# A change to a kernel

A Trainium2 kernel in raw Bass. Each change is traced through the code before it is run; then its result is given, and at the end why.

## The inputs

From the reference program:

~~~python
kernel_name = 'mk_gnn_ffn_d1_gnn_r32_bd2e38'
~~~

The reference program's inputs, by name, type and shape:

~~~text
x: float32 [3125, 256]
src: int32 [53125]
dst: int32 [53125]
L0_gnn_w: float32 [1]
L0_gnn_W1: float32 [64, 256]
L0_gnn_W2: float32 [32, 64]
L0_gnn_W3: float32 [256, 32]
L0_ffn_gamma: float32 [256]
L0_ffn_beta: float32 [256]
L0_ffn_Wr: float32 [256, 8]
L0_ffn_br: float32 [8]
L0_ffn_W1: float32 [8, 256, 512]
L0_ffn_b1: float32 [8, 512]
L0_ffn_W2: float32 [8, 512, 256]
L0_ffn_b2: float32 [8, 256]
~~~

## The kernel

This version passes the check below. Parts that the changes do not touch are left out, as marked.

~~~python
from contextlib import ExitStack
import concourse.bass as bass
from concourse import mybir
from concourse.alu_op_type import AluOpType as ALU
F32 = mybir.dt.float32
BF16 = mybir.dt.bfloat16
F16 = mybir.dt.float16
I32 = mybir.dt.int32
ACT = mybir.ActivationFunctionType
AX = mybir.AxisListType
P = 128
N = 3125
E = 53125
D = 256
T = 125
NT = N // T
G = 5
NG = NT // G
F1, F2 = 64, 32
EC = E // T
WD = 5
NQ = T // WD
NW = NT * NQ
CH = P
WC = WD * NT
WC2 = WC + 1
WB = 8
NBUF = 3
NC = -(-NQ // WB)
MAX_ROUNDS = -(-E // CH)
NX = 8
DW = D + 2
H = 512
KD, KH = D // P, H // P
NB = (2 * N + NX * (P - 1)) // P
MIN_QUADS = -(-(-(-2 * N // P)) // 4)
MAX_QUADS = NB // 4
EPS = 1e-5
MAGIC = 12582912.0
MAGIC_P = MAGIC * P
MAGIC_4P = MAGIC * 4 * P
HALF_RANGE = 2048
NO_EDGE = -2.0e5
BIG = 3.0e38
def build(nc, x, src, dst, gnn_w, gW1, gW2, gW3, gamma, beta, Wr, br, W1, b1, W2, b2, out):
    ctx = ExitStack()
    with ctx:
        def sb(name, shape, dt, where=ctx, align=32):
            return where.enter_context(nc.sbuf_tensor(name, shape, dt, align_bytes=align))
        def sem(name):
            return ctx.enter_context(nc.semaphore(name))
        def ds(start, size):
            return bass.DynSlice(start, size)
        kl_dram = nc.dram_tensor("edge_key_lo", [E + CH, 2], F32, kind="Internal").ap()
        tok_dram = nc.dram_tensor("token_rows", [T + N, DW], F32, kind="Internal").ap()
        res = sb("res", [T, NT, D], F32, align=512)
        z = sb("z", [T, NT, F1], F32)
        ident = sb("ident", [P, P], F32)
        iota = sb("iota", [P, P], F32)
        count_up = sb("count_up", [P, P], BF16)
        part = sb("part", [P, 1], F32)
        later = sb("later", [P, P], BF16)
        ones16 = sb("ones16", [P, P], BF16)
        ones = sb("ones", [P, P], F32)
        eps = sb("eps", [P, 1], F32)
        eps2 = sb("eps2", [P, 1], F32)
        zeros16 = sb("zeros16", [1, 512], BF16)
        idle16 = sb("idle16", [P, 512], BF16)
# ... lines 69 to 93 left out
        psum = ctx.enter_context(nc.psum_tensor("psum", [P, 8, 512], F32))
        acc = psum[:, 0:4, :].rearrange("p b c -> p (b c)")
        L = {n: sem("load_" + n) for n in ("dst", "src", "nextrow", "small", "few", "experts")}
        x_in = [sem(f"load_x{g}") for g in range(NG)]
        c_pool, c_dve, c_pe = sem("const_pool"), sem("const_dve"), sem("const_pe")
# ... lines 99 to 104 left out
        start_dve, start_pe, size_dve, size_pe = sem("start_dve"), sem("start_pe"), sem("size_dve"), sem("size_pe")
        idx_ready, got_key = sem("idx_ready"), sem("got_key")
        rounds_ready = sem("rounds_ready")
        gW1_centred, var_ready, std_ready, rstd_ready = sem("gW1_centred"), sem("var_ready"), sem("std_ready"), sem("rstd_ready")
        xT_psum, xT_sb, z_psum, z_sb = sem("xT_psum"), sem("xT_sb"), sem("z_psum"), sem("z_sb")
        res_sum, zhi, zrest, zmid, zsplit = sem("res_sum"), sem("zhi"), sem("zrest"), sem("zmid"), sem("zsplit")
        keyT_psum, keyT_sb = sem("keyT_psum"), sem("keyT_sb")
        onehots, win_psum, win_sb = sem("onehots"), sem("win_psum"), sem("win_sb")
        at_in, applied, cts_pad = [[sem(f"at_in{i}_{k}") for k in range(2)] for i in range(NBUF)], sem("applied"), sem("cts_pad")
        y_ready, yT_psum, yT_sb = sem("y_ready"), sem("yT_psum"), sem("yT_sb")
        h2_psum, h2_sb, h3_psum = sem("h2_psum"), sem("h2_sb"), sem("h3_psum")
        tok_var, tok_std, tok_scale, tok_norm = sem("tok_var"), sem("tok_std"), sem("tok_scale"), sem("tok_norm")
        h3_used = sem("h3_used")
        res_stored, wgt_exp, wgt_ready = sem("res_stored"), sem("wgt_exp"), sem("wgt_ready")
        tok_stored, tokT_psum, tokT_sb = sem("tok_stored"), sem("tokT_psum"), sem("tokT_sb")
        wr_ready, bias_psum, logit_psum = sem("wr_ready"), sem("bias_psum"), sem("logit_psum")
        bias_sb, logit_sb = sem("bias_sb"), sem("logit_sb")
        r_dve, r_pe = sem("r_dve"), sem("r_pe")
        pair_oh, pair_mm = sem("pair_oh"), sem("pair_mm")
        spare_ready, spare_pe, sidx_ready = sem("spare_ready"), sem("spare_pe"), sem("sidx_ready")
        ranked_ready, link_plan, plan_ready = sem("ranked_ready"), sem("link_plan"), sem("plan_ready")
        blk_oh, pair_act, blocks_ready = sem("blk_oh"), sem("pair_act"), sem("blocks_ready")
        lanes_ready, owns_ready, spare_scaled = sem("lanes_ready"), sem("owns_ready"), sem("spare_scaled")
        slots_ready, index_ready, may_scatter = sem("slots_ready"), sem("index_ready"), sem("may_scatter")
        xg_in = [sem(f"xg_in{i}") for i in range(4)]
        xgT_psum, xgT_sb, up_psum, up_sb = sem("xgT_psum"), sem("xgT_sb"), sem("up_psum"), sem("up_sb")
        w1_copied, gelu_sb = sem("w1_copied"), sem("gelu_sb")
        down_psum, biased, down_sb = sem("down_psum"), sem("biased"), sem("down_sb")
        w_masked, w_ready = sem("w_masked"), sem("w_ready")
        scattered = [sem(f"scattered{i}") for i in range(4)]
        early = ExitStack()
        b1_rows = sb("b1_rows", [NX * KH, P], F32, early)
        key_thr = sb("key_thr", [P, NW], F32, early)
        start_f = sb("start_f", [T, NG + 1], F32, early)
        start_i = sb("start_i", [T, NG], I32, early)
        gath = sb("gath", [T, NG, CH, 2], F32, early, align=512)
        keyT = sb("keyT", [P, 2, NW, 2], BF16, early)
        stats = sb("stats", [T, NT, 6], F32, early)
        mv = sb("mv", [T, NT, 2], F32, early)
        std = sb("std", [T, NT], F32, early)
        rstd = sb("rstd", [T, NT], F32, early)
        scale = sb("scale", [T, 2, NT], F32, early)
        xT = sb("xT", [P, 2, 3, 2 * KD * T], F32, early)
        zres = sb("zres", [T, NT, F1], F32, early)
        z3 = sb("z3", [T, NT, 3, F1], BF16, early)
        gW1_sb = sb("gW1_sb", [F1, D], F32, early)
        gW2_sb = sb("gW2_sb", [F2, F1], F32, early)
        gW3_sb = sb("gW3_sb", [P, 2, F2], F32, early)
        at = sb("at", [P, NBUF, NT, P], BF16, early, align=512)
        prep = ExitStack()
        edge_i = sb("edge_i", [T, 2, EC], I32, prep, align=512)
# ... lines 156 to 177 left out
        cts = sb("cts", [P, NBUF, NT, P], BF16, early, align=512)
        early.close()
        lt = ExitStack()
        w1_sb = sb("w1_sb", [P, NX, KD, H], F32, lt, align=512)
# ... lines 182 to 236 left out
        def chain(eng, s):
            st = {"base": 0, "n": 0}
            def done(ins):
                st["n"] += 1
                ins.then_inc(s, 1)
            def settle():
                eng.wait_ge(s, st["base"] + st["n"])
            def start(base):
                st["base"], st["n"] = base, 0
            return done, settle, start, st
        def spread(eng, to, from_, s):
            for p0, p1 in ((0, 112), (112, T)):
                eng.dma_start(to[p0:p1], from_[p0:p1]).then_inc(s, 16)
        def load_x(eng, g):
            spread(eng, res[:, g * G:(g + 1) * G, :], x_t[:, g * G:(g + 1) * G, :], x_in[g])
        PAIRS = ((0, 2), (2, 4), (4, 5))
        Z_BANK = (7, 0, 1, 2, 4)
        FILLED = [len(range(i, NT, NBUF)) for i in range(NBUF)]
        SHARES = ((0, 6), (6, 12), (12, 18), (18, NT))
        H3 = (6, 7, 0)
        TURN = (1, 2)
        ALL_BUT_LAST = NT - G
        halves = ((0, 3), (3, 5))
        SET = 5
        def at_count(r, i, par, half=1):
            return at_in[par][half], (r * FILLED[par] + i + 1) * 16
        PARTS = ((0, 12), (12, NT))
        PAIR_STEPS = ((0, 0, NT), (1, 0, 13), (1, 13, NT))
        def bank_of(c):
            return 4 + 2 * (c % 2)
# ... lines 267 to 269 left out
        block = ctx.enter_context(nc.Block())
        def later_tiles(eng, body):
            with eng.Fori(0, (NT - 4) // NBUF) as i:
                for par in range(NBUF):
                    body(NBUF * i + NBUF + par, i + 1, par)
            body(NT - 1, (NT - 1) // NBUF, (NT - 1) % NBUF)
        def middle_quads(eng):
            return eng.value_load(quads_i[0:1, 0:1], min_val=MIN_QUADS - 3, max_val=MAX_QUADS - 3)
        def all_blocks(eng, middle, body):
            for b in range(8):
                body(b, b % 4, b // 4, False)
            with eng.Fori(2, middle + 2) as i:
                for j in range(4):
                    body(4 * i + j, j, i, False)
            for j in range(4):
                body(4 * (middle + 2) + j, j, middle + 2, True)
        def static(b):
            return isinstance(b, int)
        @block.sync
        def _(sp):
# ... lines 290 to 310 left out
            with sp.Fori(0, n_rounds) as r:
                def turn(kt, i, par, first=False):
                    sp.wait_ge(win_sb, r * NT * NC + (kt + 1) * NC)
                    sp.nop(nofuse=True)
                    sp.wait_ge(applied, SET + r * NT + (0 if first else kt - 2))
                    sp.nop(nofuse=True)
                    for half, (h0, h1) in enumerate(PARTS):
                        sp.dma_start_transpose(at[:, par, h0:h1, :], cts[:, par, h0:h1, :].rearrange(
                            "p h d -> p (h d)")).then_inc(at_in[par][half], 16)
                for kt in range(NBUF):
                    turn(kt, 0, kt, True)
                later_tiles(sp, turn)
            sp.wait_ge(got_key, (n_rounds + 1) * 16 * NG)
            sp.nop(nofuse=True)
            sp.wait_ge(y_ready, 1)
            sp.dma_start(w1_sb[:].rearrange("p e k h -> p (e k) h"),
                         W1.rearrange("e (k p) h -> p (e k) h", p=P)).then_inc(L["experts"], 16)
            sp.dma_start(w2_sb[:].rearrange("p e k h -> p (e k) h"),
                         W2.rearrange("e (k p) h -> p (e k) h", p=P)).then_inc(L["experts"], 16)
            sp.dma_start(b2_sb[:], b2.rearrange("(a e) h -> a e h", a=1).broadcast_to([P, NX, D])).then_inc(L["experts"], 16)
            for g in range(NG):
                sp.wait_ge(h3_used, (g + 1) * len(H3))
                spread(sp, out_t[:, g * G:(g + 1) * G, :], res[:, g * G:(g + 1) * G, :], res_stored)
            sp.dma_start(tok_dram[0:T, :], zero_rows[:]).then_inc(tok_stored, 16)
            for g in range(NG):
                sp.wait_ge(tok_norm, (g + 1) * G)
                sp.wait_ge(wgt_ready, 1 if g < NG - 1 else 2)
                spread(sp, tok_t[:, g * G:(g + 1) * G, :], tok[:, g * G:(g + 1) * G, :], tok_stored)
            def let_scatter(b, j, i, last):
                if not (static(b) and b < 1):
                    rows_of = sp.value_load(landed[0:1, ds(b, 1)], min_val=16, max_val=16 * (MAX_QUADS + 1))
                    sp.wait_ge(scattered[(j - 1) % 4], rows_of)
                    sp.nop(nofuse=True)
                if not (static(b) and b < 2):
                    sp.wait_ge(scattered[(j - 2) % 4], 16 * (i + 1 if j >= 2 else i))
                sp.nop(nofuse=True).then_inc(may_scatter, 1)
            sp.wait_ge(sidx_ready, 1)
# ... lines 348 to 352 left out
        def _(pool):
# ... lines 354 to 391 left out
            def gather_edges():
                for g in range(NG):
                    pool.indirect_dma_start(out=gath[:, g, :, :].rearrange("p c k -> p (c k)"), out_offset=None,
                                            in_=kl_dram,
                                            in_offset=bass.IndirectOffsetOnAxis(ap=start_i[:, g:g + 1], axis=0)
                                            ).then_inc(got_key, 16)
# ... lines 398 to 402 left out
            with pool.Fori(0, n_rounds) as r:
                pool.wait_ge(idx_ready, r + 2)
                pool.wait_ge(keyT_psum, (r + 1) * 4)
                pool.wait_ge(applied, SET + r * NT + NT)
                pool.nop(nofuse=True)
                gather_edges()
            def gather_block(b, j, index):
                pool.indirect_dma_start(out=xg[:, j, :], out_offset=None, in_=tok_dram,
                                        in_offset=bass.IndirectOffsetOnAxis(ap=index, axis=0)
                                        ).then_inc(xg_in[j], 16)
            def scatter_block(b, j):
                pool.wait_ge(down_sb, b + 1)
                pool.wait_ge(may_scatter, b + 1)
                pool.nop(nofuse=True)
                pool.indirect_dma_start(out=out, out_offset=bass.IndirectOffsetOnAxis(ap=move[:, (j + 2) % 4, 1:2], axis=0),
                                        in_=yb[:, j, :], in_offset=None, compute_op=ALU.add).then_inc(scattered[j], 16)
            def block(b, j, i, last):
                pool.wait_ge(index_ready, b + 1)
                pool.nop(nofuse=True)
                if not last:
                    gather_block(b + 4, j, move[:, j, 0:1])
                if not (static(b) and b < 2):
                    scatter_block(b - 2, (j - 2) % 4)
# ... lines 426 to 481 left out
        def _(act):
# ... lines 483 to 485 left out
            act.wait_ge(L["src"], 32)
            act.activation(hi_f[:], edge_i[:, 1, :], ACT.Identity, bias=hi_bias[0:T, 0:1], scale=1.0 / T).then_inc(hi_got, 1)
            for k in (1, 2):
                act.wait_ge(hi_got, k)
                act.activation(hi_f[:], hi_f[:], ACT.Identity, bias=hi_bias[0:T, k:k + 1]).then_inc(hi_got, 1)
            act.wait_ge(c_pe, 1)
            act.copy(gW1T[:].rearrange("p k f -> p (k f)"), psum[:, 7, 0:2 * F1]).then_inc(c_act, 1)
            act.copy(gW2T[:], psum[0:F1, 7, 2 * F1:2 * F1 + F2]).then_inc(c_act, 1)
            act.wait_ge(c_more, 2)
            act.copy(gW3T[0:F2, :], psum[0:F2, 7, 160:160 + D]).then_inc(c_act, 1)
            act.copy(b1T[:].rearrange("p e c -> p (e c)"), psum[:, 7, 416:416 + NX * KH]).then_inc(c_act, 1)
            def copy_xT(g):
                if g >= 2:
                    act.wait_ge(z_psum, g - 1)
                for i, (t0, t1) in enumerate(PAIRS):
                    n, k = (t1 - t0) * KD * T, g * len(PAIRS) + i
                    act.wait_ge(xT_psum, k + 1)
                    act.copy(xT[:, g % 2, i, 0:n], psum[:, 5 + k % 2, 0:n]).then_inc(xT_sb, 1)
            def deviation(g):
                act.wait_ge(var_ready, g + 1)
                act.activation(std[:, g * G:(g + 1) * G], mv[:, g * G:(g + 1) * G, 1], ACT.Sqrt,
                               bias=eps[0:T, :]).then_inc(std_ready, 1)
            def scale_z(g):
                grp = slice(g * G, (g + 1) * G)
                act.wait_ge(z_psum, g + 1)
                act.wait_ge(rstd_ready, g + 1)
                for i, t in enumerate(range(g * G, (g + 1) * G)):
                    act.activation(z[:, t, :], psum[0:T, Z_BANK[g], i * F1:(i + 1) * F1], ACT.Copy,
                                   scale=rstd[:, t:t + 1]).then_inc(z_sb, 1)
                act.wait_ge(z_sb, (g + 1) * G)
                act.copy(z3[:, grp, 0, :], z[:, grp, :]).then_inc(zhi, 1)
            def copy_mid(g):
                act.wait_ge(zrest, g + 1)
                act.copy(z3[:, g * G:(g + 1) * G, 1, :], zres[:, g * G:(g + 1) * G, :]).then_inc(zmid, 1)
            for g in range(NG + 2):
                if g < NG:
# ... lines 522 to 529 left out
            with act.Fori(0, n_rounds) as r:
                for i, (w0, w1) in enumerate(((0, 4 * T), (4 * T, NW))):
                    act.wait_ge(keyT_psum, r * 4 + 2 + i + 1)
                    act.copy(keyT[:, 1, w0:w1, :], psum[:, 6 + i, 0:w1 - w0].unsqueeze(2).broadcast_to(
                        [P, w1 - w0, 2])).then_inc(keyT_sb, 1)
                def window(kt, par, c):
                    nw = min(WB, NQ - c * WB)
                    nb, wb = (2, WB // 2) if nw == WB else (1, nw)
                    bank = bank_of(c)
                    act.wait_ge(win_psum, 1 + r * NT * NC + kt * NC + c + 1)
                    d0 = c * WB * WD
                    act.copy(cts[:, par, :, d0:d0 + nw * WD].rearrange("p h (b d) -> p b h d", b=nb),
                             psum[:, bank:bank + nb, 0:wb * WC].rearrange("p b (d h) -> p b h d", h=NT)).then_inc(win_sb, 1)
                def tile(kt, i, par):
                    for half in range(2):
                        act.wait_ge(*at_count(r, i - 1, par, half))
                    for c in range(NC):
                        window(kt, par, c)
                for kt in range(NBUF):
                    for c in range(NC):
                        window(kt, kt, c)
                later_tiles(act, tile)
                for par in range(NBUF):
                    for half in range(2):
                        act.wait_ge(*at_count(r, FILLED[par] - 1, par, half))
            def relu_y(g):
                for h, (t0, t1) in enumerate(halves):
                    act.wait_ge(yT_psum, g * 2 + h + 1)
                    act.activation(y1T[:, t0:t1, :].rearrange("p t n -> p (t n)"), psum[0:F1, 4 + h, 0:(t1 - t0) * T],
                                   ACT.Relu).then_inc(yT_sb, 1)
            def relu_h2(g):
                for h, (t0, t1) in enumerate(halves):
                    act.wait_ge(h2_psum, g * 2 + h + 1)
                    act.activation(h2T[0:F2, t0:t1, :].rearrange("p t n -> p (t n)"), psum[0:F2, 4 + h, 0:(t1 - t0) * T],
                                   ACT.Relu).then_inc(h2_sb, 1)
            def deviation2(g):
                act.wait_ge(tok_var, g + 1)
                act.activation(std_2[:, g * G:(g + 1) * G], mv2[:, g * G:(g + 1) * G, 1], ACT.Sqrt,
                               bias=eps2[0:T, :], scale=1.0 + EPS).then_inc(tok_std, 1)
            def normalise2(g):
                act.wait_ge(tok_scale, g + 1)
                for t in range(g * G, (g + 1) * G):
                    act.activation(tok[:, t, 0:D], res[:, t, :], ACT.Identity, bias=shift2[:, t:t + 1],
                                   scale=rstd2[:, t:t + 1]).then_inc(tok_norm, 1)
            def copy_tokT(g):
                for t in range(G):
                    act.wait_ge(tokT_psum, g * G + t + 1)
                    act.copy(tokT[:, :, t, :], psum[:, TURN[(g * G + t) % len(TURN)], 0:KD * T].rearrange(
                        "p (k n) -> p k n", k=KD)).then_inc(tokT_sb, 1)
# ... lines 579 to 599 left out
            for k in range(2):
                act.wait_ge(blk_oh, k + 1)
                act.activation(oh_val[:, k, 1].rearrange("p t b -> p (t b)"), oh_val[:, k, 2].rearrange("p t b -> p (t b)"),
                               ACT.Copy, scale=part[0:T, :]).then_inc(pair_act, 1)
            act.wait_ge(L["experts"], 48)
            act.wait_ge(blocks_ready, 1)
            def copy_w1(b, j):
                e = act.value_load(ebi[0:1, ds(b, 1)], min_val=0, max_val=NX - 1)
                if not (static(b) and b < 2):
                    act.wait_ge(up_psum, b - 1)
                act.copy(w1_now[:, j % 2, :, :].rearrange("p k h -> p (k h)"),
                         w1_sb[:, ds(e, 1), :, :].rearrange("p a k h -> p (a k h)")).then_inc(w1_copied, 1)
            copy_w1(0, 0)
            act.wait_ge(owns_ready, 2)
            for t in range(2):
                act.activation(spare_val[:, t].rearrange("p e b -> p (e b)"), owns16[:].rearrange("p e b -> p (e b)"),
                               ACT.Copy, scale=tok_id[:, 1, t:t + 1]).then_inc(spare_scaled, 1)
            def block(b, j, i, last):
                if not (last and j == 3):
                    copy_w1(b + 1, j + 1)
                act.wait_ge(up_sb, b + 1)
                if not (static(b) and b < 2):
                    act.wait_ge(down_psum, b - 1)
                act.activation(hT[:, j % 2, :, :].rearrange("p k n -> p (k n)"),
                               up[:, j % 2, :, :].rearrange("p k n -> p (k n)"), ACT.Gelu).then_inc(gelu_sb, 1)
            all_blocks(act, middle_quads(act), block)
        @block.tensor
        def _(pe):
            def keep_busy(n, bank):
                for _ in range(n):
                    pe.matmul(psum[:, bank, :], idle16[:, 0:P], idle16[:], start=True, stop=True)
            def add_nothing(n):
                for _ in range(n):
                    pe.matmul(psum[:, 0, :], idle16[:, 0:P], idle16[:], start=False, stop=True, skip_group_check=True)
            pe.wait_ge(idle_ready, 1)
            pe.wait_ge(L["dst"], 32)
            keep_busy(18, 7)
            pe.wait_ge(c_dve, 1)
            pe.wait_ge(gW1_centred, 1)
            pe.wait_ge(L["small"], 64)
# ... lines 640 to 646 left out
            def turn_x_rows(g):
                pe.wait_ge(x_in[g], 32)
                for i, (t0, t1) in enumerate(PAIRS):
                    n = g * len(PAIRS) + i
                    if n >= 2:
                        pe.wait_ge(xT_sb, n - 1)
                    for t in range(t0, t1):
                        for k in range(KD):
                            c = ((t - t0) * KD + k) * T
                            last = pe.transpose(psum[:, 5 + n % 2, c:c + T], res[:, g * G + t, k * P:(k + 1) * P], ident[0:T, 0:T])
                    last.then_inc(xT_psum, 1)
            def first_layer(g):
                for i, (t0, t1) in enumerate(PAIRS):
                    pe.wait_ge(xT_sb, g * len(PAIRS) + i + 1)
                    for t in range(t0, t1):
                        for k in range(KD):
                            c = ((t - t0) * KD + k) * T
                            last = pe.matmul(psum[0:T, Z_BANK[g], t * F1:(t + 1) * F1], xT[:, g % 2, i, c:c + T], gW1T[:, k, :],
                                             start=(k == 0), stop=(k == KD - 1))
                last.then_inc(z_psum, 1)
            def crossing_rows():
                pe.wait_ge(crossing, 2)
                for g in range(NG):
                    grp = slice(g * T, (g + 1) * T)
                    pe.matmul(psum[0:T, g, 0:EC + 1], crossed[:, grp], dst16[:], start=True, stop=True)
                    pe.matmul(psum[0:T, g, EC + 1:EC + 2], passed[:, grp], one16[:], start=True, stop=True).then_inc(rows_psum, 1)
# ... lines 673 to 697 left out
            for b in range(4):
                pe.matmul(psum[:, b, :], ones16[0:1, :], zeros16[:], start=True, stop=True).then_inc(applied, 1)
            for s_ in (applied, win_psum):
                pe.matmul(psum[:, 5, :], ones16[0:1, :], zeros16[:], start=True, stop=True).then_inc(s_, 1)
# ... lines 702 to 704 left out
            with pe.Fori(0, n_rounds) as r:
# ... lines 706 to 714 left out
                add_nothing(14)
                def window(kt, par, c, early):
                    if c % 2 == 0:
                        pe.wait_ge(onehots, (r * NT + kt) * 4 + 2 + c)
                    if not early:
                        pe.wait_ge(win_sb, r * NT * NC + kt * NC + c - 1)
                    for q in range(c * WB, min((c + 1) * WB, NQ)):
                        i = q - c * WB
                        last = pe.matmul(psum[:, bank_of(c) + i // 4, (i % 4) * WC:(i % 4 + 1) * WC],
                                         oh_lo[:, par, q, :], oh_col[:, par, q, 0:WC], start=True, stop=True)
                    last.then_inc(win_psum, 1)
                def apply(kt, i, par, c):
                    if c % 2 == 0:
                        pe.wait_ge(*at_count(r, i, par, c // 2))
                    for h in range(*SHARES[c]):
                        for k in range(3):
                            last = pe.matmul(acc[:, h * F1:(h + 1) * F1], at[0:T, par, h, :],
                                             z3[:, ds(kt, 1), k, :].rearrange("p a f -> p (a f)"),
                                             start=False, stop=True, skip_group_check=True)
                    if c == NC - 1:
                        last.then_inc(applied, 1)
                for kt in range(NBUF):
                    for c in range(NC):
                        window(kt, kt, c, kt == 0 and c < 2)
                        if kt >= 2:
                            apply(kt - 2, 0, kt - 2, c)
                    if kt < 2:
                        add_nothing(8)
                def tile(kt, i, par):
                    for c in range(NC):
                        window(kt, par, c, False)
                        apply(kt - 2, i if par == 2 else i - 1, (par + 1) % NBUF, c)
                later_tiles(pe, tile)
                for kt in (NT - 2, NT - 1):
                    for c in range(NC):
                        apply(kt, kt // NBUF, kt % NBUF, c)
            pe.wait_ge(L["few"], 80)
            def turn_y(g):
                pe.wait_ge(y_ready, g + 1)
                if g >= 1:
                    pe.wait_ge(h2_sb, 2 * g)
                for h, (t0, t1) in enumerate(halves):
                    for t in range(t0, t1):
                        last = pe.transpose(psum[0:F1, 4 + h, (t - t0) * T:(t - t0 + 1) * T], y1[:, g * G + t, :], ident[0:T, 0:T])
                    last.then_inc(yT_psum, 1)
            def second_layer(g):
                for h, (t0, t1) in enumerate(halves):
                    pe.wait_ge(yT_sb, g * 2 + h + 1)
                    pe.matmul(psum[0:F2, 4 + h, 0:(t1 - t0) * T], gW2T[:], y1T[:, t0:t1, :].rearrange("p t n -> p (t n)"),
                              start=True, stop=True).then_inc(h2_psum, 1)
            def third_layer(g):
                for i in range(len(H3)):
                    if g >= 1:
                        pe.wait_ge(h3_used, (g - 1) * len(H3) + i + 1)
                    if i == 0 and g < 2:
                        keep_busy(4, H3[0])
                    for t in range(2 * i, min(2 * i + 2, G)):
                        pe.wait_ge(h2_sb, g * 2 + (1 if t < 3 else 2))
                        c = (t % 2) * D
                        last = pe.matmul(psum[0:T, H3[i], c:c + D], h2T[:, t, :], gW3T[:], start=True, stop=True)
                    last.then_inc(h3_psum, 1)
            def turn_tokens(g):
                for t in range(G):
                    i = g * G + t
                    pe.wait_ge(tok_norm, i + 1)
                    if i >= len(TURN):
                        pe.wait_ge(tokT_sb, i + 1 - len(TURN))
                    for k in range(KD):
                        last = pe.transpose(psum[:, TURN[i % len(TURN)], k * T:(k + 1) * T], tok[:, i, k * P:(k + 1) * P], ident[0:T, 0:T])
                    last.then_inc(tokT_psum, 1)
            def logits(g):
                if g == 0:
                    pe.wait_ge(bias_sb, 1)
                if g == NG - 1:
                    pe.wait_ge(logit_sb, 1)
                for t in range(G):
                    pe.wait_ge(tokT_sb, g * G + t + 1)
                    c = P + (g * G + t) * NX
                    for k in range(KD):
                        last = pe.matmul(psum[0:T, 3, c:c + NX], tokT[:, k, t, :], wr_gam[:, k, :], start=(k == 0), stop=(k == KD - 1))
                last.then_inc(logit_psum, 1)
# ... lines 796 to 799 left out
            for k in range(NG + 2):
# ... lines 801 to 815 left out
                if k == NG:
                    pe.wait_ge(h3_used, NG * len(H3))
                    keep_busy(10, H3[0])
                if 0 <= k - 1 < NG:
# ... lines 820 to 840 left out
            def turn_x(b, j, i):
                pe.wait_ge(xg_in[j], 16 * (i + 1))
                if not (static(b) and b < 2):
                    pe.wait_ge(xgT_sb, b - 1)
                for k in range(KD):
                    last = pe.transpose(psum[:, 6 + j % 2, k * P:(k + 1) * P], xg[:, j, k * P:(k + 1) * P], ident[:])
                last.then_inc(xgT_psum, 1)
            def up_mm(b, j):
                pe.wait_ge(w1_copied, b + 1)
                pe.wait_ge(xgT_sb, b + 1)
                if not (static(b) and b < 2):
                    pe.wait_ge(up_sb, b - 1)
                for c in range(KH):
                    for k in range(KD):
                        last = pe.matmul(psum[:, j % 2, c * P:(c + 1) * P],
                                         w1_now[:, j % 2, k, c * P:(c + 1) * P],
                                         xgT[:, j % 2, k, :], start=(k == 0), stop=(k == KD - 1))
                last.then_inc(up_psum, 1)
            def down_mm(b, j):
                e = pe.value_load(ebi[0:1, ds(b, 1)], min_val=0, max_val=NX - 1)
                pe.wait_ge(gelu_sb, b + 1)
                if not (static(b) and b < 2):
                    pe.wait_ge(down_sb, b - 1)
                for k in range(KH):
                    last = pe.matmul(psum[:, 4 + j % 2, 0:D], hT[:, j % 2, k, :], w2_sb[:, ds(e, 1), k, :].rearrange("p a h -> p (a h)"),
                                     start=(k == 0), stop=(k == KH - 1))
                last.then_inc(down_psum, 1)
            def spare_rows():
                pe.wait_ge(spare_scaled, 2)
                pe.wait_ge(spare_ready, 1)
                for t in range(2):
                    for e in range(NX):
                        last = pe.matmul(psum[:, 2, 0:NB], oh_spare[:, t, e, :], spare_val[:, t, e, :],
                                         start=(t == 0 and e == 0), stop=(t == 1 and e == NX - 1))
                last.then_inc(spare_pe, 1)
            turn_x(0, 0, 0)
            def expert_step(b, j, i, last):
                if not (last and j == 3):
                    turn_x(b + 1, (j + 1) % 4, i if j < 3 else i + 1)
                up_mm(b, j)
                if static(b) and b == 1:
                    spare_rows()
                if not (static(b) and b < 1):
                    down_mm(b - 1, (j - 1) % 4)
# ... lines 885 to 888 left out
        def _(dve):
            done, settle, start, st = chain(dve, link_dve)
            def floor_of(out, in_, add, scale):
                done(dve.tensor_scalar(out, in_, add, scale, ALU.add, ALU.mult))
                settle()
                done(dve.tensor_scalar(out, out, 0.5, MAGIC, ALU.subtract, ALU.add))
                settle()
                done(dve.tensor_scalar(out, out, MAGIC, None, ALU.subtract))
                settle()
            dve.wait_ge(c_pool, 2)
            dve.tensor_scalar(ident[:], iota[:], part[:], None, ALU.is_equal).then_inc(c_dve, 1)
            dve.tensor_scalar(later[:], iota[:], part[:], None, ALU.is_gt).then_inc(c_dve, 1)
            done(dve.memset(one16[:], 1.0))
            done(dve.memset(dst16[:, EC:EC + 1], 1.0))
            done(dve.memset(inv[:], 0.0))
            done(dve.memset(cnt[:], 0.0))
            dve.wait_ge(c_pool, 12)
            dve.wait_ge(L["dst"], 32)
            done(dve.tensor_scalar(dst16[:, 0:EC], edge_i[:, 0, :], -float(HALF_RANGE), None, ALU.add))
            settle()
            done(dve.tensor_scalar(ends[:, 0:1], dst16[:, 0:1], float(NT), None, ALU.mult))
            done(dve.tensor_scalar(ends[:, 1:2], dst16[:, EC - 1:EC], float(NT), None, ALU.mult))
# ... lines 911 to 925 left out
            def moments(g):
                dve.wait_ge(x_in[g], 32)
                for t in range(g * G, (g + 1) * G):
                    done(dve.bn_stats(stats[:, t, :], res[:, t, :]))
                settle()
                for t in range(g * G, (g + 1) * G):
                    last = dve.bn_aggr(mv[:, t, :], stats[:, t, :])
                last.then_inc(var_ready, 1)
            def scales(g):
                dve.wait_ge(std_ready, g + 1)
                dve.reciprocal(rstd[:, g * G:(g + 1) * G], std[:, g * G:(g + 1) * G]).then_inc(rstd_ready, 1)
# ... lines 937 to 973 left out
            def rest_of_hi(g):
                grp = slice(g * G, (g + 1) * G)
                dve.wait_ge(zhi, g + 1)
                dve.tensor_tensor(zres[:, grp, :], z[:, grp, :], z3[:, grp, 0, :], ALU.subtract).then_inc(zrest, 1)
            def rest_of_mid(g):
                grp = slice(g * G, (g + 1) * G)
                dve.wait_ge(zmid, g + 1)
                dve.tensor_tensor(z3[:, grp, 2, :], zres[:, grp, :], z3[:, grp, 1, :], ALU.subtract).then_inc(zsplit, 1)
# ... lines 982 to 1014 left out
            with dve.Fori(0, n_rounds) as r:
# ... lines 1016 to 1025 left out
                dve.wait_ge(keyT_sb, (r + 1) * 4)
                def onehot(kt, par, i):
                    to, a = (oh_lo, 1) if i % 2 == 0 else (oh_col, 0)
                    n = P if i % 2 == 0 else WC2
                    q0, q1 = ((0, 2 * WB), (2 * WB, NQ))[i // 2]
                    shape = [P, q1 - q0, n // 2, 2]
                    keys = keyT[:, a, ds(kt * NQ + q0, q1 - q0), :]
                    counts = count_up[:, 0:n].rearrange("p (n w) -> p n w", w=2)
                    dve.tensor_tensor(to[:, par, q0:q1, :].rearrange("p q (n w) -> p q n w", w=2),
                                      counts.unsqueeze(1).broadcast_to(shape), keys.unsqueeze(2).broadcast_to(shape),
                                      ALU.is_equal).then_inc(onehots, 1)
                def tile(kt, i, par):
                    dve.wait_ge(win_psum, 1 + r * NT * NC + (kt - 2) * NC)
                    for k in range(4):
                        onehot(kt, par, k)
                for kt in range(NBUF):
                    for k in range(4):
                        onehot(kt, kt, k)
                later_tiles(dve, tile)
                dve.wait_ge(win_psum, 1 + (r + 1) * NT * NC)
                assert st["n"] == 1, st["n"]
            done, settle, start, st = chain(dve, link_late)
            dve.wait_ge(L["few"], 80)
            for t in range(NT):
                dve.tensor_scalar(res[:, t, :], res[:, t, :], scale[:, 0, t:t + 1], scale[:, 1, t:t + 1],
                                  ALU.mult, ALU.add).then_inc(res_sum, 1)
            dve.wait_ge(res_sum, NT)
            dve.wait_ge(applied, SET + n_rounds * NT)
            def y_group(g):
                dve.scalar_tensor_tensor(y1[:, g * G:(g + 1) * G, :].rearrange("p t f -> p (t f)"),
                                         z[:, g * G:(g + 1) * G, :].rearrange("p t f -> p (t f)"), w_sb[0:T, :],
                                         acc[0:T, g * G * F1:(g + 1) * G * F1], ALU.mult, ALU.add).then_inc(y_ready, 1)
            def residual_group(g):
                for i in range(len(H3)):
                    dve.wait_ge(h3_psum, g * len(H3) + i + 1)
                    for t in range(2 * i, min(2 * i + 2, G)):
                        c = (t % 2) * D
                        last = dve.scalar_tensor_tensor(res[:, g * G + t, :], psum[0:T, H3[i], c:c + D], 0.0,
                                                        res[:, g * G + t, :], ALU.max, ALU.add)
                    last.then_inc(h3_used, 1)
                dve.wait_ge(h3_used, (g + 1) * len(H3))
            def moments2(g):
                for t in range(g * G, (g + 1) * G):
                    done(dve.bn_stats(stats2[:, t, :], res[:, t, :]))
                settle()
                for t in range(g * G, (g + 1) * G):
                    last = dve.bn_aggr(mv2[:, t, :], stats2[:, t, :])
                last.then_inc(tok_var, 1)
            def scales2(g):
                grp = slice(g * G, (g + 1) * G)
                dve.wait_ge(tok_std, g + 1)
                done(dve.reciprocal(rstd2[:, grp], std_2[:, grp]))
                settle()
                dve.scalar_tensor_tensor(shift2[:, grp], mv2[:, grp, 0], -1.0, rstd2[:, grp], ALU.mult, ALU.mult).then_inc(tok_scale, 1)
            for g in range(NG):
                y_group(g)
            dve.wait_ge(bias_psum, 1)
            dve.tensor_tensor(br_bet[:], psum[0:T, 3, P - NX:P], br_sb[:], ALU.add).then_inc(bias_sb, 1)
            dve.wait_ge(bias_sb, 1)
            for k in range(NG + 1):
                if k >= 1:
                    scales2(k - 1)
                if k < NG:
                    residual_group(k)
                    moments2(k)
            def top_two(t0, t1):
                ts, n = slice(t0, t1), t1 - t0
                shape = [T, n, NX]
                def over_experts(v):
                    return v.unsqueeze(2).broadcast_to(shape)
                def largest(v, m, a):
                    done(dve.tensor_reduce(m, v, AX.X, ALU.max))
                    settle()
                    done(dve.tensor_tensor(rt[0][:, ts, :], v, over_experts(m), ALU.is_equal))
                    settle()
                    done(dve.tensor_tensor(rt[1][:, ts, :], rt[0][:, ts, :], ex_m8[:, ts, :], ALU.mult))
                    settle()
                    done(dve.tensor_reduce(a, rt[1][:, ts, :], AX.X, ALU.min))
                    settle()
                def chosen(k, a):
                    done(dve.tensor_tensor(mask[:, k, ts, :], ex_m8[:, ts, :], over_experts(a), ALU.is_equal))
                dve.tensor_tensor(logit[:, ts, :], psum[0:T, 3, P + t0 * NX:P + t1 * NX].rearrange("p (t e) -> p t e", e=NX),
                                  br_bet[:].unsqueeze(1).broadcast_to(shape), ALU.add).then_inc(logit_sb, 1)
                dve.wait_ge(logit_sb, 1 if t0 == 0 else 2)
                largest(logit[:, ts, :], top[:, 0, ts], top[:, 1, ts])
                chosen(0, top[:, 1, ts])
                settle()
                done(dve.scalar_tensor_tensor(rt[2][:, ts, :], mask[:, 0, ts, :], -BIG, logit[:, ts, :], ALU.mult, ALU.add))
                settle()
                largest(rt[2][:, ts, :], top[:, 2, ts], top[:, 4, ts])
                dve.tensor_tensor(top[:, 3, ts], top[:, 2, ts], top[:, 0, ts], ALU.subtract).then_inc(r_dve, 1)
                chosen(1, top[:, 4, ts])
                settle()
            def weights(t0, t1):
                ts = slice(t0, t1)
                dve.wait_ge(wgt_exp, 1 if t0 == 0 else 2)
                done(dve.tensor_scalar(top[:, 0, ts], top[:, 3, ts], 1.0, None, ALU.add))
                settle()
                done(dve.reciprocal(tok[:, ts, D], top[:, 0, ts]))
                settle()
                dve.tensor_tensor(tok[:, ts, D + 1], tok[:, ts, D], top[:, 3, ts], ALU.mult).then_inc(wgt_ready, 1)
# ... lines 1127 to 1157 left out
            def twice(v):
                return v.unsqueeze(len(v.shape)).broadcast_to(list(v.shape) + [2])
# ... lines 1160 to 1162 left out
            def over(v, n):
                return v.unsqueeze(2).broadcast_to([T, v.shape[1], n // 2, 2])
            def counts(table, nt, n):
                return table[0:T, 0:n].rearrange("p (n w) -> p n w", w=2).unsqueeze(1).broadcast_to([T, nt, n // 2, 2])
            def halves_of(v):
                return v.rearrange("p t (n w) -> p t n w", w=2)
            for k in range(2):
                dve.tensor_tensor(halves_of(oh_val[:, k, 2]), counts(count_up, NT, NB), over(pblk16[:, k], NB),
                                  ALU.is_equal).then_inc(blk_oh, 1)
            for k, t0, t1 in PAIR_STEPS:
                dve.wait_ge(blk_oh, k + 1)
                dve.tensor_tensor(halves_of(oh_val[:, k, 0, t0:t1]), halves_of(oh_val[:, k, 2, t0:t1]), over(tile16[:, t0:t1], NB),
                                  ALU.mult)
                dve.tensor_tensor(halves_of(oh_lane[:, k, t0:t1]), counts(count_down, t1 - t0, P), over(plane16[:, k, t0:t1], P),
                                  ALU.is_equal).then_inc(pair_oh, 1)
            done(dve.memset(moves[:, NB:NB + 6, 0], 0))
            done(dve.memset(moves[:, 0:6, 1], 0))
# ... lines 1180 to 1184 left out
            done(dve.tensor_scalar(quads_f[:, 0:1], ends_of[0:1, NX - 1:NX], 2.0 * P - 0.5, MAGIC_4P, ALU.add, ALU.add))
            dve.wait_ge(pair_mm, len(PAIR_STEPS))
            tile_no, node, second = (psum[:, 3, v * NB:(v + 1) * NB] for v in range(3))
            done(dve.tensor_copy(slot[:, 7, :], node))
# ... lines 1189 to 1203 left out
            def spare_onehot():
                dve.wait_ge(lanes_ready, 1)
                shape = [T, 2 * NX, P // 2, 2]
                dve.tensor_tensor(oh_spare[:].rearrange("p t e (n w) -> p (t e) n w", w=2),
                                  count_up[0:T, :].rearrange("p (n w) -> p n w", w=2).unsqueeze(1).broadcast_to(shape),
                                  spare_lane16[:].unsqueeze(2).broadcast_to(shape), ALU.is_equal).then_inc(spare_ready, 1)
# ... lines 1210 to 1226 left out
            def copy_x(b, j):
                dve.wait_ge(xgT_psum, b + 1)
                if not (static(b) and b < 2):
                    dve.wait_ge(up_psum, b - 1)
                for k in range(KD):
                    last = dve.tensor_scalar(xgT[:, j % 2, k, :], psum[:, 6 + j % 2, k * P:(k + 1) * P], gamT[:, k:k + 1],
                                             betT[:, k:k + 1], ALU.mult, ALU.add)
                last.then_inc(xgT_sb, 1)
            def next_moves(b, j):
                dve.tensor_copy(move[:, j, :], moves[:, ds(b + 4, 1), :].rearrange("p a k -> p (a k)")).then_inc(index_ready, 1)
            def mask_weights(b, j):
                if not (static(b) and b < 4):
                    dve.wait_ge(down_sb, b - 3)
                dve.tensor_tensor(w_pair[:, j, :], xg[:, j, D:DW], which[:, ds(b, 1), :].rearrange("p a k -> p (a k)"),
                                  ALU.mult).then_inc(w_masked, 1)
            def row_weight(b, j):
                dve.wait_ge(w_masked, b + 1)
                dve.tensor_tensor(w_row[:, j:j + 1], w_pair[:, j, 0:1], w_pair[:, j, 1:2], ALU.add).then_inc(w_ready, 1)
            def add_b1(b, j):
                e = dve.value_load(ebi[0:1, ds(b, 1)], min_val=0, max_val=NX - 1)
                dve.wait_ge(up_psum, b + 1)
                if not (static(b) and b < 2):
                    dve.wait_ge(gelu_sb, b - 1)
                dve.tensor_tensor(up[:, j % 2, :, :], psum[:, j % 2, :].rearrange("p (c n) -> p c n", n=P),
                                  b1T[:, ds(e, 1), :].rearrange("p a c -> p (a c)").unsqueeze(2).broadcast_to([P, KH, P]),
                                  ALU.add).then_inc(up_sb, 1)
            def add_b2(b, j, i):
                e = dve.value_load(ebi[0:1, ds(b, 1)], min_val=0, max_val=NX - 1)
                dve.wait_ge(down_psum, b + 1)
                if not (static(b) and b < 4):
                    dve.wait_ge(scattered[j], 16 * i)
                dve.tensor_tensor(yb[:, j, :], psum[:, 4 + j % 2, 0:D], b2_sb[:, ds(e, 1), :].rearrange("p a h -> p (a h)"),
                                  ALU.add).then_inc(biased, 1)
                dve.wait_ge(w_ready, b + 1)
                dve.wait_ge(biased, b + 1)
                dve.tensor_scalar(yb[:, j, :], yb[:, j, :], w_row[:, j:j + 1], None, ALU.mult).then_inc(down_sb, 1)
# ... lines 1263 to 1284 left out
_INS = ['x', 'src', 'dst', 'L0_gnn_w', 'L0_gnn_W1', 'L0_gnn_W2', 'L0_gnn_W3', 'L0_ffn_gamma', 'L0_ffn_beta',
        'L0_ffn_Wr', 'L0_ffn_br', 'L0_ffn_W1', 'L0_ffn_b1', 'L0_ffn_W2', 'L0_ffn_b2']
_OUTS = [((N, D), 'float32')]
def kernel(**inputs):
# ... lines 1289 to 1294 left out
    for name in _INS:
        a = _np.ascontiguousarray(inputs[name])
        arrays[f"in_{name}_dram"] = a
        args.append(nc.dram_tensor(f"in_{name}_dram", a.shape, _mybir.dt.from_np(a.dtype), kind="ExternalInput").ap())
    for i, (shape, dtype) in enumerate(_OUTS):
        dt = _mybir.dt.from_np(_np.dtype(dtype))
        args.append(nc.dram_tensor(f"out_{i}_dram", shape, dt, kind="ExternalOutput").ap())
# ... lines 1302 to 1305 left out
~~~

## The check

Each version is built for the chip and then run in the instruction-level simulator with its race detector on. The run must end, and the outputs must be finite and agree with the reference within bounds. A version can fail by a data race, a semaphore race, a deadlock, NaN or inf, wrong values, a read of memory that it has not written, or a refusal by the build. The simulator fills memory that was never written with NaN and refuses most reads of bytes that still belong to an earlier tile. The race detector takes semaphore waits and drains, with what follows from them, as order. Queue order serves between TensorE's matmuls and transposes, except in the row-tile case below; on another engine it does not order a compute instruction's write after an earlier compute instruction's read, whatever the distance. It also counts as data races, when nothing orders them, two engines on one PSUM bank and 32-partition quadrant, reads included; two matmuls from different row tiles of one tiling mode into one bank and quadrant; and two Pool instructions in which different Q7 cores both read or both write the same 16 partitions, the cores being counted from each operand's start partition. A wait on an engine's compute instruction covers its earlier compute instructions. Most reads of SBUF or PSUM bytes last written under another tensor's name are refused, padding included.

## Change 1, to the kernel above

~~~diff
--- before.py
+++ after.py
@@ -56,6 +56,7 @@
         res = sb("res", [T, NT, D], F32, align=512)
         z = sb("z", [T, NT, F1], F32)
         ident = sb("ident", [P, P], F32)
+        ident16 = sb("ident16", [P, P], BF16)
         iota = sb("iota", [P, P], F32)
         count_up = sb("count_up", [P, P], BF16)
         part = sb("part", [P, 1], F32)
@@ -111,6 +112,7 @@
         keyT_psum, keyT_sb = sem("keyT_psum"), sem("keyT_sb")
         onehots, win_psum, win_sb = sem("onehots"), sem("win_psum"), sem("win_sb")
         at_in, applied, cts_pad = [[sem(f"at_in{i}_{k}") for k in range(2)] for i in range(NBUF)], sem("applied"), sem("cts_pad")
+        last_psum, last_sb = sem("last_psum"), sem("last_sb")
         y_ready, yT_psum, yT_sb = sem("y_ready"), sem("yT_psum"), sem("yT_sb")
         h2_psum, h2_sb, h3_psum = sem("h2_psum"), sem("h2_sb"), sem("h3_psum")
         tok_var, tok_std, tok_scale, tok_norm = sem("tok_var"), sem("tok_std"), sem("tok_scale"), sem("tok_norm")
@@ -251,7 +253,10 @@
             spread(eng, res[:, g * G:(g + 1) * G, :], x_t[:, g * G:(g + 1) * G, :], x_in[g])
         PAIRS = ((0, 2), (2, 4), (4, 5))
         Z_BANK = (7, 0, 1, 2, 4)
-        FILLED = [len(range(i, NT, NBUF)) for i in range(NBUF)]
+        FILLED = [len(range(i, NT - 1, NBUF)) for i in range(NBUF)]
+        LAST = (NT - 1) % NBUF
+        TURNS = [(h, min(h + 4, NT), 4 + h // 4 % 4) for h in range(0, NT, 4)]
+        SCALED_EARLY = 3 * G
         SHARES = ((0, 6), (6, 12), (12, 18), (18, NT))
         H3 = (6, 7, 0)
         TURN = (1, 2)
@@ -319,7 +324,7 @@
                             "p h d -> p (h d)")).then_inc(at_in[par][half], 16)
                 for kt in range(NBUF):
                     turn(kt, 0, kt, True)
-                later_tiles(sp, turn)
+                later_tiles(sp, lambda kt, i, par: None if static(kt) else turn(kt, i, par))
             sp.wait_ge(got_key, (n_rounds + 1) * 16 * NG)
             sp.nop(nofuse=True)
             sp.wait_ge(y_ready, 1)
@@ -549,6 +554,10 @@
                     for c in range(NC):
                         window(kt, kt, c)
                 later_tiles(act, tile)
+                act.wait_ge(applied, SET + r * NT + NT - NBUF)
+                for i, (h0, h1, bank) in enumerate(TURNS):
+                    act.wait_ge(last_psum, r * len(TURNS) + i + 1)
+                    act.copy(at[0:T, LAST, h0:h1, :].rearrange("p h s -> p (h s)"), psum[0:T, bank, 0:(h1 - h0) * P]).then_inc(last_sb, 1)
                 for par in range(NBUF):
                     for half in range(2):
                         act.wait_ge(*at_count(r, FILLED[par] - 1, par, half))
@@ -723,8 +732,8 @@
                         last = pe.matmul(psum[:, bank_of(c) + i // 4, (i % 4) * WC:(i % 4 + 1) * WC],
                                          oh_lo[:, par, q, :], oh_col[:, par, q, 0:WC], start=True, stop=True)
                     last.then_inc(win_psum, 1)
-                def apply(kt, i, par, c):
-                    if c % 2 == 0:
+                def apply(kt, i, par, c, turned=False):
+                    if c % 2 == 0 and not turned:
                         pe.wait_ge(*at_count(r, i, par, c // 2))
                     for h in range(*SHARES[c]):
                         for k in range(3):
@@ -745,9 +754,24 @@
                         window(kt, par, c, False)
                         apply(kt - 2, i if par == 2 else i - 1, (par + 1) % NBUF, c)
                 later_tiles(pe, tile)
-                for kt in (NT - 2, NT - 1):
-                    for c in range(NC):
-                        apply(kt, kt // NBUF, kt % NBUF, c)
+                def turn_last(steps):
+                    for h0, h1, bank in steps:
+                        for h in range(h0, h1):
+                            last = pe.matmul(psum[0:T, bank, (h - h0) * P:(h - h0 + 1) * P], cts[:, LAST, h, 0:T], ident16[:],
+                                             start=True, stop=True)
+                        last.then_inc(last_psum, 1)
+                pe.wait_ge(c_dve, 3)
+                pe.wait_ge(win_sb, (r + 1) * NT * NC)
+                turn_last(TURNS[0:4])
+                for c in (0, 1):
+                    apply(NT - 2, (NT - 2) // NBUF, (NT - 2) % NBUF, c)
+                pe.wait_ge(last_sb, r * len(TURNS) + 3)
+                turn_last(TURNS[4:])
+                for c in (2, 3):
+                    apply(NT - 2, (NT - 2) // NBUF, (NT - 2) % NBUF, c)
+                for c in range(NC):
+                    pe.wait_ge(last_sb, r * len(TURNS) + -(-SHARES[c][1] // 4))
+                    apply(NT - 1, 0, LAST, c, True)
             pe.wait_ge(L["few"], 80)
             def turn_y(g):
                 pe.wait_ge(y_ready, g + 1)
@@ -898,6 +922,7 @@
             dve.wait_ge(c_pool, 2)
             dve.tensor_scalar(ident[:], iota[:], part[:], None, ALU.is_equal).then_inc(c_dve, 1)
             dve.tensor_scalar(later[:], iota[:], part[:], None, ALU.is_gt).then_inc(c_dve, 1)
+            dve.tensor_scalar(ident16[:], iota[:], part[:], None, ALU.is_equal).then_inc(c_dve, 1)
             done(dve.memset(one16[:], 1.0))
             done(dve.memset(dst16[:, EC:EC + 1], 1.0))
             done(dve.memset(inv[:], 0.0))
@@ -1046,10 +1071,11 @@
                 assert st["n"] == 1, st["n"]
             done, settle, start, st = chain(dve, link_late)
             dve.wait_ge(L["few"], 80)
-            for t in range(NT):
-                dve.tensor_scalar(res[:, t, :], res[:, t, :], scale[:, 0, t:t + 1], scale[:, 1, t:t + 1],
-                                  ALU.mult, ALU.add).then_inc(res_sum, 1)
-            dve.wait_ge(res_sum, NT)
+            def scale_res(t0, t1):
+                for t in range(t0, t1):
+                    dve.tensor_scalar(res[:, t, :], res[:, t, :], scale[:, 0, t:t + 1], scale[:, 1, t:t + 1],
+                                      ALU.mult, ALU.add).then_inc(res_sum, 1)
+            scale_res(0, SCALED_EARLY)
             dve.wait_ge(applied, SET + n_rounds * NT)
             def y_group(g):
                 dve.scalar_tensor_tensor(y1[:, g * G:(g + 1) * G, :].rearrange("p t f -> p (t f)"),
@@ -1086,8 +1112,11 @@
                 if k >= 1:
                     scales2(k - 1)
                 if k < NG:
+                    dve.wait_ge(res_sum, (k + 1) * G)
                     residual_group(k)
                     moments2(k)
+                    if SCALED_EARLY + k * G < NT:
+                        scale_res(SCALED_EARLY + k * G, SCALED_EARLY + (k + 1) * G)
             def top_two(t0, t1):
                 ts, n = slice(t0, t1), t1 - t0
                 shape = [T, n, NX]
~~~

### Trace

1. Hunks in order.
 - `ident16`, `[P, P]` BF16, is added: 256 B per partition.
 - Semaphores `last_psum` and `last_sb` are added.
 - `FILLED` now counts tiles 0..23. `LAST`, `TURNS` and `SCALED_EARLY` are new.
 - SP skips the DMA transpose of tile 24.
 - ACT waits on `applied`, then copies PSUM banks 4..7 into `at[0:T, LAST]`.
 - `apply` gains `turned`.
 - The PE tail transposes tile 24 by matmul with `ident16`, between the applies of tiles 23 and 24.
 - DVE writes `ident16`, a third `c_dve` increment.
 - `res` scaling becomes `scale_res`: tiles 0..14 before `y_group`, the rest inside the loop over k.
 - A `res_sum` wait is added before `residual_group`.

2. Constants. NT = 25 and NBUF = 3, so `FILLED` goes from 9, 8, 8 to 8, 8, 8, and LAST = 0. `4 + h // 4 % 4` groups as 4 + ((h//4)%4). TURNS is therefore (0,4,4), (4,8,5), (8,12,6), (12,16,7), (16,20,4), (20,24,5), (24,25,6): seven steps. SCALED_EARLY = 15. NC = 4.

3. Do the `at_in` counts still agree with the DMAs? `later_tiles` runs i = 0..6, giving kt = 3..23 with non-integer kt, then `body(24, 8, 0)` with an int kt, which the lambda drops. Each parity therefore gets 8 transposes per half per round.
 ACT `tile(24, 8, 0)` waits `at_count(r, 7, 0)` = (8r+8)*16, which is tile 21's transpose, so `cts[:, 0]` is free. PE at tile 24 applies tile 22 with i = 7, par = 1: (8r+8)*16. The tail applies tile 23 with i = 7, par = 2: the same count. All values are reached exactly.

4. Is the new transpose right? `psum[0:T, bank, ...]` receives `cts[:, LAST, h, 0:T]`.T @ `ident16`, so out[d, s] = cts[s, d]. That is the layout `apply` reads through `at[0:T, par, h, :]`. K is 128, M is 125, N is 128, with both operands BF16. Four heads fill 512 fp32, one bank. ACT reads PSUM and writes SBUF, which is legal. The values are already BF16, so passing through fp32 loses nothing. Partitions 125..127 of `at` are not read.

5. `ident16`: `iota` and `part` are covered by `dve.wait_ge(c_pool, 2)`, and PE waits `c_dve` 3 before use. It is a DVE write with one SBUF tensor and a pointer scalar, like `ident` beside it.

6. Can the windows' banks collide with the turns? Windows use banks 4..7. PE waits `win_sb` >= (r+1)*100, so ACT has read every window. The first four turns fill 4, 5, 6, 7, and ACT reads each after its `last_psum` value. Turns 5..7 reuse 4, 5, 6 after `last_sb` >= 7r+3, the count that releases those three banks. The applies use banks 0..3. The last share waits `last_sb` 7r+7 (ceil(25/4) = 7), so next-round writes and `turn_y` in banks 4 and 5 follow ACT's reads.

7. May ACT write `at[:, 0]`? Its last reader is the apply of tile 21. ACT waits SET + 25r + 22, meaning tiles 0..21 are applied. The next round's DMA into `at[:, 0]` waits SET + 25(r+1), after the apply of tile 24. ACT's next writes to `cts[:, 0]` come after its own wait on `last_psum` 7r+7, which covers PE's reads. These close.

8. Does the tail deadlock? PE issues all windows of tile 24 and the apply of tile 22, then waits on ACT's windows, which need only `win_psum` and tile 21's transposes. ACT then needs 22 applies, already issued before that wait. Tile 23's transpose needs `applied` SET + 25r + 21. No cycle appears.

9. `scale_res`, counts first. `res_sum` reaches 15 early, 20 at the end of k = 0 and 25 at the end of k = 1. The waits (k+1)*5 are 5, 10, 15, 20, 25. Each is met by earlier DVE instructions, and the scaling of a group precedes its `residual_group`. The arithmetic on `res` is unchanged.

10. `scale_res` also reads `scale[:, 0, t:t + 1]` and `scale[:, 1, t:t + 1]`. Do those bytes still hold `scale` when the late tiles run? The declaration is `scale = sb("scale", [T, 2, NT], F32, early)`. After `early.close()` the first allocation in `lt` is `w1_sb`, `[P, NX, KD, H]` F32 = 8*2*512*4 = 32,768 B per partition.
 From the early base: `b1_rows` 512 B, `key_thr` 2,500 B, `start_f` and `start_i`, `gath` 5,120 B on a 512 boundary, `keyT` 5,000 B, `stats` 600 B, `mv` 200 B, `std` and `rstd` 100 B each. `scale` thus starts near 14.8 KB and ends near 15.0 KB, inside the first 32 KB. The exact base alignment shifts this by less than 512 B. `w1_sb` starts at the reused base, and partitions 0..124 are common.

11. What orders the load of `w1_sb` after the reads of `scale`? SP has `sp.wait_ge(got_key, (n_rounds + 1) * 16 * NG)`, which guards `gath`, then `sp.wait_ge(y_ready, 1)`, then the DMA into `w1_sb`. `y_ready` reaches 1 at `y_group(0)`. In the old code, all 25 scalings and `dve.wait_ge(res_sum, NT)` preceded that instruction, so the wait covered every read of `scale`.
 Now only tiles 0..14 precede it. `scale_res(15, 20)` runs after five `y_group` calls, the bias add, `residual_group(0)` and `moments2(0)`; `scale_res(20, 25)` runs one trip later. SP has no wait on `res_sum`, and the other waits before this DMA are met without those reads.

12. Could another edge save it? DVE does not wait `L["experts"]` ahead of `scale_res` in the printed lines, and such a wait would make it read overwritten bytes anyway. `residual_group(0)` waits `h3_psum`, which needs ReLU copies and matmuls after `y_ready`, so the DMA may start or land before the late reads. No printed chain runs from a late read of `scale` to the DMA.

13. Other reads of early buffers after `y_ready` 1: PE's reads of `at` and `z3` end before `applied` reaches its last value, and ACT's new copies precede those applies through `last_sb`. Only `scale` is exposed.

14. Weighing. The tile-24 transpose closes everywhere, its riskiest access being ACT's write to `at[:, 0]`, ordered by the wait on `applied`. The moved scaling does not close: DVE reads of `scale` for tiles 15..24 and SP's DMA write of `w1_sb` touch the same SBUF bytes with no order on any schedule. If the DMA bytes land first, the read would also meet another tensor's bytes, and the values would be wrong; but the missing order is what is certain. The forecast is a data race between the `w1_sb` load and `scale_res`, with a refused read of overwritten bytes the second possibility.

Verdict before the run: it fails with a data race (chance of passing: 4 in 100).

### Result

The version failed with a data race.

~~~text
RaceCondition: Single-core race (core 0)
READ(scale) without proper synchronization with prior op WRITE(w1_sb) that updates load_experts to 16, but this READ only waited on load_experts >= 0. The prior op is SDMA packets on HWDGE queue of SP (qSPDynamicHW) engines 0,1,2,3,4,5,6,7,8,9,10,11,12,13,14,15 (#69 on engine 0).
Prior Instruction I-188 :  SP DMACopy wait:S[y_ready]>=1 out=[dt.float32@w1_sb_set:[[8192, 128], [512, 16], [1, 512]]] in=[dt.float32@in_L0_ffn_W1_dram_set:[[512, 128], [65536, 16], [1, 512]]] queue=qSPDynamicHW mode=Copy oob_is_err=True cce_op=AluOpType.bypass single_packet=False ant_dge_precooked=True  update:S[load_experts]+=16
Current Instruction I-4879 : DVE TensorScalarPtr out=[dt.float32@res_set+3840:[[6400, 125], [1, 256]]] in=[dt.float32@res_set+3840:[[6400, 125], [1, 256]], dt.float32@scale_set+15:[[50, 125], [1, 1]], dt.float32@scale_set+40:[[50, 125], [1, 1]]] op0=AluOpType.mult reverse0=False op1=AluOpType.add reverse1=False apply_transpose=False is_tensor_scalar_addr=False is_scalar_tensor_tensor=False is_tensor_tensor_scan=False negate_second_output=False  update:S[res_sum]++1
~~~

## Trying a fix

Steps 10 and 11 found this fault. The read of `scale_set+15` and `scale_set+40` is tile 15 (`res_set+3840` is 15*256), the first late tile. The write of `w1_sb` carries only `S[y_ready]>=1`. The load must wait for all NT `res_sum` increments; the last DVE scaling also follows `y_group(0)`.

~~~diff
--- before.py
+++ after.py
@@ -328,5 +328,5 @@
             sp.wait_ge(got_key, (n_rounds + 1) * 16 * NG)
             sp.nop(nofuse=True)
-            sp.wait_ge(y_ready, 1)
+            sp.wait_ge(res_sum, NT)
             sp.dma_start(w1_sb[:].rearrange("p e k h -> p (e k) h"),
                          W1.rearrange("e (k p) h -> p (e k) h", p=P)).then_inc(L["experts"], 16)
~~~

`res_sum` reaches 25 once, at the end of k = 1, after every read of `scale` and every `y_group`, so the new wait covers the old one. No space is added. The new risk is a deadlock: DVE's first two trips need ACT's `tok_std` and PE's `h3_psum`, and no printed wait on that path needs the expert weights or SP's stores. Left-out lines or a hidden second race remain possible. Chance of passing: 87 in 100.

The patched version passed the check.

The run confirms that ordering the load behind the last scaling removes the race, with no deadlock; the patched version was not run on a chip. It cures the fault and keeps the late scaling. It gives up the overlap of the `w1_sb`, `w2_sb` and `b2_sb` loads with DVE's first two trips. "The load must wait" is too strong: declaring `scale` outside `early` would also end the sharing of bytes.

## Why change 1 failed

The rule, from the check, is that a DMA's write and another engine's read of the same bytes must be ordered by semaphore waits or drains, or by what follows from them. A wait on a DVE compute instruction covers that instruction and DVE's earlier compute instructions, not its later ones. Before the change, all 25 scalings and `dve.wait_ge(res_sum, NT)` stood ahead of `y_group(0)`, which protected these bytes. After it, the scalings of tiles 15 to 24 come later than `y_group(0)`, so `sp.wait_ge(y_ready, 1)` no longer covers their reads of `scale`.

A chip is likely harmed (not run): the Trainium skill's overview calls unsynchronised access to the same memory a real hazard.

The trace in hindsight. The forecast was right, by the real cause. Steps 10 and 11 decided it, and both hold. Step 1 misplaces the matmul transpose of tile 24: `turn_last(TURNS[0:4])` stands before the apply of tile 23 and `turn_last(TURNS[4:])` between its shares 1 and 2, so none of it stands between the applies of tiles 23 and 24. The verdict does not rest on this. Recounted: seven entries in `TURNS`, `FILLED` 8, 8, 8, `res_sum` 15, 20, 25, `last_sb` 7r+3 and 7r+7, and `scale` near 14.8 to 15.0 KB. The patched version keeps the matmul transpose of tile 24 unchanged and passes, so the conclusions of steps 3 to 8 are borne out under the check. Step 12 rested on printed lines only.

To carry over. When reads or writes are moved past an instruction whose semaphore releases memory for reuse, check every operand, small scalars included, for a lifetime that ends at that release.
